# A change to a kernel

A Trainium2 kernel in raw Bass. Each change is traced through the code before it is run; then its result is given, and at the end why.

## The inputs

From the reference program:

~~~python
kernel_name = 'mk_audio_tower_d1_tok_audfeat256_r4_4c1b69'
~~~

The reference program's inputs, by name, type and shape:

~~~text
x: float32 [8, 4, 375]
L0_tok_W1: float32 [64, 4]
L0_tok_b1: float32 [64]
L0_tok_W2: float32 [64, 64]
L0_tok_b2: float32 [64]
L0_tok_W3: float32 [64, 4]
L0_tok_b3: float32 [64]
L0_tok_W4: float32 [64, 64]
L0_tok_b4: float32 [64]
L0_attn_edge_index: int32 [2, 16384]
L0_attn_edge_attr: float32 [16384, 3]
L0_attn_Wq: float32 [64, 64]
L0_attn_bq: float32 [64]
L0_attn_Wk: float32 [64, 64]
L0_attn_bk: float32 [64]
L0_attn_Wv: float32 [64, 64]
L0_attn_bv: float32 [64]
L0_attn_Wo: float32 [64, 64]
L0_attn_bo: float32 [64]
L0_attn_We: float32 [3, 8]
L0_attn_be: float32 [8]
L0_ffn_W_gat: float32 [64, 16]
L0_ffn_att_src: float32 [4, 4]
L0_ffn_att_dst: float32 [4, 4]
L0_ffn_b_gat: float32 [16]
L0_ffn_ln_gamma: float32 [16]
L0_ffn_ln_beta: float32 [16]
L0_ffn_W1: float32 [4, 64, 128]
L0_ffn_b1: float32 [4, 128]
L0_ffn_W2: float32 [4, 128, 64]
L0_ffn_b2: float32 [4, 64]
L0_ffn_edge_index: int32 [2, 262144]
~~~

## The kernel

This version passes the check below. Parts that the changes do not touch are left out, as marked.

~~~python
from contextlib import ExitStack
from itertools import chain
import numpy as np
import concourse.bass as bass
from concourse import mybir
F32 = mybir.dt.float32
F16 = mybir.dt.float16
BF16 = mybir.dt.bfloat16
I32 = mybir.dt.int32
ALU = mybir.AluOpType
ACT = mybir.ActivationFunctionType
AX = mybir.AxisListType.X
MAX_ALL = bass.bass_isa.ReduceOp.max
B, DIN, L, D = 8, 4, 375, 64
STEPS = 8
H, HD = 8, 8
M = B * L
P = 125
KT = L // P
NT = M // P
GH, EX = 4, 4
GF = GH * EX
HID = 2 * D
E_ATT = 16384
JA = E_ATT // 128
E_GAT = 262144
JG = E_GAT // 128
LAST = M - 1
EPS = 1e-5
NEG = -1e30
MAGIC = 12582912.0
CAP = 104
OWN_PARTS, OWN_KEEP = 8, 24
RANKS = 8
# ... lines 35 to 42 stand in the diff
GROUP = 64
PART, KEEP = 128, 24
REAL_PART, KEEP_REAL = 256, 24
N_REAL = JG // REAL_PART
REALS = N_REAL * KEEP_REAL
BELOW = M - 0.75
NOT_COUNTED = -65536.0
NPART = JG // PART
WIDE, MORE = 1024, 16
NWIDE = JG // WIDE
KEPT = NPART * KEEP + NWIDE * MORE
HOTS = KEPT // 16
LO, HI = 64, 47
HALF_IOTA = 192
FINDS = (L + 7) // 8
RES = 2 * GH + GF
Q_PART = (0, 0, 1, 0, 2, 1)
K_PART = (0, 1, 0, 2, 0, 1)
BIAS_ROW = 8 * len(Q_PART)
MAX_ROW = BIAS_ROW + 3
MAX_PARTS = 2
ONES_ROW = 3 * H
def constants():
    bf = mybir.dt.np(BF16)
    sel = np.zeros((128, 2, 3, 4, 128), np.float32)
    ext = np.zeros((128, 4, 128), np.float32)
    q_ones = np.zeros((128, 1), np.float32)
    for h in range(H):
        pair, base = h // 2, 64 * (h % 2)
        for c, (qp, kp) in enumerate(zip(Q_PART, K_PART)):
            for d in range(HD):
                sel[h * HD + d, 0, qp, pair, base + c * HD + d] = 1
                sel[64 + h * HD + d, 1, kp, pair, base + c * HD + d] = 1
# ... lines 76 to 87 left out
    return {
        "c_sel": sel.astype(bf), "c_ext": ext.astype(bf), "c_q_ones": q_ones,
# ... lines 90 to 94 left out
def graph_transformer_block(nc, x, w_step, w_in, w_mix, w_c,
# ... lines 96 to 100 left out
    with ctx:
        def sb(name, shape, dt=F32):
            return ctx.enter_context(nc.sbuf_tensor(name, shape, dt))
        def sem(name):
            return ctx.enter_context(nc.semaphore(name))
# ... lines 106 to 110 left out
        ps = ctx.enter_context(nc.psum_tensor("ps", [128, 8, 512], F32))
# ... lines 112 to 128 left out
        sel = sb("sel", [128, 2, 3, 4, 128], BF16)
# ... lines 130 to 132 left out
        eyeb = sb("eyeb", [128, 128], BF16)
# ... lines 134 to 260 left out
        over_i = sb("over_i", [1, 2], I32)
# ... lines 262 to 266 left out
        gate = sb("gate", [128, NT, EX])
# ... lines 268 to 274 left out
        yexp = view(0, 0, [NT, EX, D])
# ... lines 276 to 343 left out
        gat_read = sem("gat_read")
        tab_ready = sem("tab_ready")
        tab_out = sem("tab_out")
        lastrow_in = sem("lastrow_in")
        gathered = sem("gathered")
        gathered_mid = sem("gathered_mid")
        packed_in = sem("packed_in")
        extra_counted = sem("extra_counted")
        starts_done = sem("starts_done")
        lanes_ready = sem("lanes_ready")
        picks_done = sem("picks_done")
        pack_ready = sem("pack_ready")
        spread_ready = sem("spread_ready")
        spread_done = sem("spread_done")
        spread_read = sem("spread_read")
        ends_known = sem("ends_known")
        lists_ready = sem("lists_ready")
        hid_full = sem("hid_full")
        hid_ready = sem("hid_ready")
        y_full = sem("y_full")
        y_copied = sem("y_copied")
        exp_in = sem("exp_in")
        exp_out = sem("exp_out")
        res_ready = sem("res_ready")
        near_out = sem("near_out")
        middle_out = sem("middle_out")
        late_out = sem("late_out")
        ends_late = sem("ends_late")
# ... lines 372 to 378 stand in the diff
        flags_done = sem("flags_done")
        over_own = sem("over_own")
        over_ready = sem("over_ready")
        g_next = sem("g_next")
        g_raw_in = sem("g_raw_in")
        g_lists = sem("g_lists")
        g_gathered = sem("g_gathered")
        g_rows_in = sem("g_rows_in")
        g_ends_gathered = sem("g_ends_gathered")
        g_exp_in = sem("g_exp_in")
        g_exp_out = sem("g_exp_out")
        g_res = sem("g_res")
        g_res_out = sem("g_res_out")
        g_ends_in = sem("g_ends_in")
        ones_set = sem("ones_set")
        xT_ones_set = sem("xT_ones_set")
        cut = sem("cut")
        ncut = sem("ncut")
        rden_ready = sem("rden_ready")
        block = ctx.enter_context(nc.Block())
        class Own:
            def __init__(self, eng, own):
                self.eng, self.own, self.n = eng, own, 0
            def did(self, ins):
                ins.then_inc(self.own, 1)
                self.n += 1
            def settle(self):
                self.eng.wait_ge(self.own, self.n)
        def take(eng, s, n):
            eng.wait_ge(s, n)
            eng.sem_clear(s)
        def if_lists_overflowed(eng, body, at_end=None):
            eng.wait_ge(over_ready, 1)
            over = eng.value_load(over_i[0:1, 0:1], min_val=0, max_val=1)
            with eng.If(over > 0):
                with eng.Fori(0, E_GAT // GROUP) as i:
                    body(i)
                if at_end:
                    at_end()
        SOON = B - 2
# ... lines 419 to 428 stand in the diff
        TOK_ORDER = (0, 2, 4, 6, 1, 3, 5, 7)
        C_BANK, VAR_BANK = (0, 1, 3, 4), (5, 2, 5, 2)
        N_WEIGHTS = 11
        FIRST = [("qk", 0, 0), ("q0", 0, 0), ("k0", 0, 0), ("score", 0, 0), ("score", 1, 0), ("q1", 0, 0), ("k1", 0, 0),
                 ("score", 2, 0), ("q2", 0, 0), ("k2", 0, 0), ("score", 3, 0), ("q3", 0, 0), ("k3", 0, 0), ("score", 4, 0),
                 ("cut0", 0, 0), ("qk", 0, 1), ("v", 0, 0), ("rows0", 0, 0), ("rows1", 0, 0), ("score", 5, 0), ("max0", 0, 0), ("q0", 0, 1), ("k0", 0, 1),
                 ("score", 6, 0), ("q1", 0, 1), ("k1", 0, 1), ("score", 7, 0), ("q2", 0, 1), ("k2", 0, 1),
                 ("cut1", 0, 0), ("q3", 0, 1), ("k3", 0, 1), ("rows2", 0, 0), ("rows3", 0, 0)]
        ASIDE = [[("pv0", -1), ("qk", 2)], [("max1", 0), ("norm1", -1)], [("q0", 2), ("k0", 2)], [("cut0", 1), ("onT", -1), ("v", 1)],
                 [("pv1", 0), ("out", -1)], [("max0", 1), ("q1", 2), ("k1", 2)], [("norm0", 0), ("q2", 2), ("k2", 2)],
                 [("cut1", 1), ("q3", 2), ("k3", 2)]]
        row_at = []
        PRIVATE = ("score", "step", "cut0", "cut1", "extra")
        MADE_BY = {"norm0": "pv1", "norm1": "pv0", "onT": "norm1", "out": "onT"}
        def order(ahead, behind=1):
            seq = []
            for k in range(H):
                aside = [(kind, k, off) for kind, off in ASIDE[k]]
                extra = [("extra", k, 0)]
                seq.append(("step", k, 0))
                seq += extra + aside if k in (0, H // 2) else aside + extra
            if not ahead:
                seq += [("pv0", H, 0), ("norm1", H, 0), ("onT", H, 0), ("out", H, 0)]
            return [step for step in seq if -behind <= step[2] <= ahead]
        row_at += [[kind for kind, _, _ in FIRST if kind not in PRIVATE].index(f"rows{q}") for q in range(B // 2)]
        def shared(seq):
            return sum(kind not in PRIVATE for kind, _, _ in seq)
        N_FIRST, N_ZERO, N_TURN = shared(FIRST), shared(order(2, 0)), shared(order(2))
# ... lines 457 to 465 left out
        def bc(ap, axis, shape):
            return ap.unsqueeze(axis).to_broadcast(shape)
# ... lines 468 to 483 left out
        def _(sp):
# ... lines 485 to 493 left out
            for a, b_ in ((sel[:, :, :, :, :], c_sel), (ext[:, :, :], c_ext), (q_ones[:, :], c_q_ones),
                          (eyeb[:, :], c_eyeb), (qk_scale[:, :], c_scale)):
# ... lines 496 to 517 left out
            part_out(0, NEAR, near_out)
            sp.wait_ge(res_ready, 2)
            part_out(NEAR, SPLIT, middle_out)
# ... lines 521 to 525 left out
            part_out(SPLIT, CAP, late_out)
# ... lines 527 to 534 left out
            for half, t in enumerate((UPPER, LOWER)):
                sp.wait_ge(out_ready, half + 1)
# ... lines 537 to 539 left out
        def _(pool):
# ... lines 541 to 555 left out
            pool.wait_ge(xT_ones_set, 1)
            pool.wait_ge(edges_in, 32)
            pool.tensor_scalar(f_below, dst_i, -1.0, BELOW, ALU.mult, ALU.add).then_inc(counts_keyed, 1)
            pool.tensor_scalar(f_count, src_i, float(LAST), NOT_COUNTED, ALU.is_lt, ALU.mult).then_inc(counts_keyed, 1)
            pool.wait_ge(counts_keyed, 2)
            pool.tensor_tensor(f_count, f_count, f_below, ALU.add).then_inc(counts_keyed, 1)
            pool.wait_ge(counts_keyed, 3)
            gather_attributes()
            pool.wait_ge(keys_done, 1)
            constant_rows()
            pool.wait_ge(slots_ready, 1)
            pool.wait_ge(exchange_zeroed, 16)
            for c in range(CAP):
                pool.indirect_dma_start(
                    out=exchange, out_offset=bass.IndirectOffsetOnAxis(ap=slot_i[:, c:c + 1], axis=0),
                    in_=lane_list[:, c:c + 1], in_offset=None,
                    bounds_check=P * SLOTS - 1, oob_is_err=False).then_inc(scattered, 16)
            pool.wait_ge(scattered, 16 * CAP)
            pool.dma_start(own_tab[0:P, :], exchange.rearrange("(p s) a -> p (s a)", p=P)).then_inc(table_in, 16)
            def gather_rows(first, end, done):
                for c in range(first, end):
                    pool.indirect_dma_start(
                        out=got[:, c, :], out_offset=None, in_=node_rows,
                        in_offset=bass.IndirectOffsetOnAxis(ap=src_idx[:, c:c + 1], axis=0)).then_inc(done, 16)
            def gather_ends(first, end, done, table=edge_rows, idx=end_idx):
                for t in range(first, end):
                    pool.indirect_dma_start(
                        out=ends[:, t, :], out_offset=None, in_=table,
# ... lines 584 to 596 stand in the diff
            gather_ends(TOP, NT, ends_in, part_rows[0:P * NEAR, :], part_idx)
            pool.wait_ge(middle_out, 16)
            gather_ends(MID, TOP, ends_late, part_rows[0:P * SPLIT, :], part_idx)
            pool.wait_ge(late_out, 16)
            gather_ends(0, MID, ends_late, part_rows, part_idx)
            def landed(done, n, tell):
                pool.wait_ge(done, 16 * n)
                pool.dma_reset(range(done.num, done.num + 1))
                pool.sem_clear(done)
                pool.sem_inc(tell, 1)
            def group_rows(i):
                take(pool, g_lists, 1)
                gather_rows(0, GROUP, g_gathered)
                landed(g_gathered, GROUP, g_rows_in)
                take(pool, g_res_out, 16)
# ... lines 612 to 628 stand in the diff
                rows = slice(32 * (b // 2), 32 * (b // 2) + n)
                return rows, tok_x[rows, b, :]
            def add_input(b, stop):
                rows, x_rows = ones_and_x(b, 6)
                return pe.matmul(ps[:, b, 0:L], win[rows, :], x_rows, start=True, stop=stop)
            def turned(b, r):
                return b % 4 > 1 and r % 2 == 1
            def quarter(b, r, way):
                at = 64 * (way ^ turned(b, r - 1))
                to = 64 * (way ^ turned(b, r))
                return pe.matmul(ps[to:to + 64, b, 0:L], wstep[at:at + 64, at:at + 64],
                                 state[at:at + 64, b, 2 * way:2 * way + L], start=False, stop=True)
            pe.wait_ge(tok_in, 80)
            for b in TOK_ORDER:
                add_input(b, True).then_inc(tok_sum, 1)
            pe.wait_ge(state_zeroed, 1)
            pe.wait_ge(step_in, 16)
            for r in range(1, STEPS):
                for four in (0, 4):
                    for j in range(four, four + 4):
                        pe.wait_ge(tok_state, (r - 1) * B + (j + 1))
                        add_input(TOK_ORDER[j], False)
                    for j in (four, four + 2):
                        one, two = TOK_ORDER[j:j + 2]
                        for way in range(2):
                            for b in (one, two):
                                mm = quarter(b, r, way)
                                if way:
# ... lines 657 to 705 left out
            def pass_through(kind, par, half, i, b, made):
# ... lines 707 to 714 left out
                elif kind == "v":
# ... lines 716 to 718 left out
                elif kind in ("q0", "q1", "q2", "q3"):
# ... lines 720 to 723 left out
                    for part_ in range(3):
                        mm = pe.matmul(misc[:, 0:L], sel[0:64, 0, part_, pair, :], parts[0:64, part_, :],
# ... lines 726 to 728 left out
                        pe.matmul(beside[:, 0:L], sel[64:128, 1, part_, pair, :], parts[64:128, part_, :],
                                  start=(part_ == 0), stop=False)
                    mm = pe.matmul(beside[:, 0:L], ext[64:128, pair, :], biasT[64:128, :], start=False, stop=True)
                elif kind in ("max0", "max1"):
                    g = int(kind[3])
                    pe.wait_ge(negmax_ready, 2 * b + g + 1)
                    for k in range(KT):
                        mm = pe.matmul(misc[0:MAX_PARTS * H // 2, k * P:(k + 1) * P],
                                       nparts[0:P, g, k, :, :, :].rearrange("p w r c -> p (w r c)"),
                                       eyeb[0:P, 0:P], start=True, stop=True)
                elif kind in ("pv0", "pv1"):
# ... lines 740 to 745 left out
                elif kind in ("norm0", "norm1"):
# ... lines 747 to 749 left out
                elif kind in ("rows0", "rows1", "rows2", "rows3"):
                    for k in range(KT):
                        mm = pe.transpose(misc[0:P, k * 128:(k + 1) * 128], hT[:, int(kind[4]), k * P:(k + 1) * P], eye[:, :])
                elif kind == "onT":
# ... lines 754 to 756 left out
                elif kind == "out":
# ... lines 758 to 763 left out
            for k in range(KT):
                mm = pe.matmul(ps[64:64 + 3 * H, 7, k * P:(k + 1) * P], bparts[0:P, k, :, :].rearrange("p h c -> p (h c)"),
                               eyeb[0:P, 0:P], start=True, stop=True)
# ... lines 767 to 772 left out
            for kind, k, off in FIRST[1:]:
# ... lines 774 to 786 left out
                elif kind not in PRIVATE:
# ... lines 788 to 790 left out
            def turn(b, par, half, i, ahead, behind=1):
                made = {}
                for kind, k, off in order(ahead, behind):
# ... lines 794 to 803 left out
                                           qst[here:here + 64, par, pair, :], start=True, stop=True)
                            if t != 1:
                                mm.then_inc(scoreT_full, 1)
                            if ahead:
                                pe.wait_ge(max_done, (b + 1) * (KT * H) + (KT * (k - 1) + t + 1))
                                mm = pe.matmul(ps[0:P, t, 0:L], qst[there:there + 64, 1 - par, pair, t * P:(t + 1) * P],
                                               kst[there:there + 64, 1 - par, pair, :], start=True, stop=True)
                                mm.then_inc(score_full, 1)
                    elif kind not in PRIVATE:
                        if kind[0] != "k":
                            if kind == "pv0" and not off and not ahead:
                                pe.wait_ge(exp_done, 2 * B * H + 2)
                            pass_through(kind, (par + off) % 2, half, i, b + off, made)
                        made[kind] = i
                        i = i + 1
            turns(pe, turn)
            def gat(q):
                pe.wait_ge(pairs_ready, q + 1)
                for j in range(KT):
                    i = q * KT + j
                    mm = pe.matmul(ps[0:P, 7, i * 2 * GF:(i + 1) * 2 * GF], pairs[:, q, j * P:(j + 1) * P], wgat[:, :],
                                   start=True, stop=True)
                mm.then_inc(gat_done, 1)
            pe.wait_ge(even_free, (N_SHARED + 1) // 2)
            pe.wait_ge(odd_free, N_SHARED // 2)
            for q in range(B // 2):
                pe.wait_ge(xn_ready, 2 * q + 2)
                turn_xn(q)
# ... lines 832 to 837 stand in the diff
                pe.wait_ge(lanes_ready, 1)
                for k in range(PACKS):
                    mm = pe.matmul(ps[:, 4, 64 + 32 * k:64 + 32 * k + EXTRA + 2], lane_of[0:P, 128 * k:128 * k + 128],
                                   picks[0:P, :], start=True, stop=True)
# ... lines 842 to 847 stand in the diff
                half = EXTRA // 2
                for j in range(2):
                    for k in range(PACKS):
                        mm = pe.matmul(ps[0:P, 4 + j, 192:192 + half * (GF + GH)], lane_hot[:, k, 0:P],
                                       spread[:, k, j * half:(j + 1) * half, :].rearrange("p c f -> p (c f)"),
                                       start=(k == 0), stop=(k == PACKS - 1))
                mm.then_inc(spread_done, 1)
            pe.sem_inc(y_full, SLOTS_OF_HID)
            def histogram(i, slot, first=False, last=False):
                pe.wait_ge(hot_ready, i + 1)
                for j in range(0, 16, 2):
                    mm = pe.matmul(ps[0:2 * HI, 7, 0:2 * LO], hot_hi[:, slot, j:j + 2, :].rearrange("p j n -> p (j n)"),
                                   hot_lo[:, slot, j:j + 2, :].rearrange("p j n -> p (j n)"),
                                   start=(first and j == 0), stop=(last and j == 14))
                mm.then_inc(hist_done, 1)
            def two_hidden(n):
                q, e, _ = round_of(n)
                for w in range(2):
                    rows = slice(64 * w, 64 * w + 64)
                    pe.matmul(ps[:, (n + w) % SLOTS_OF_HID, 0:L], w1s[rows, e, :], pairs[rows, q, :],
                              start=True, stop=True).then_inc(hid_full, 1)
            def outputs(n):
                _, e, _ = round_of(n)
                pe.wait_ge(y_copied, n + 1)
                for k in range(KT):
                    mm = pe.matmul(ps[0:P, 4 + n % 2, k * D:(k + 1) * D], hid[:, n % SLOTS_OF_HID, k * P:(k + 1) * P], w2s[:, e, :],
                                   start=True, stop=True)
                mm.then_inc(y_full, 1)
# ... lines 876 to 878 left out
            pe.wait_ge(gat_read, 1)
            for n in range(ROUNDS):
                if n == SPREAD + 1:
# ... lines 882 to 885 left out
                if n == SPREAD + 1:
# ... lines 887 to 899 left out
        def _(act):
# ... lines 901 to 935 left out
            def passed(kind, par, half, i, b):
# ... lines 937 to 943 left out
                elif kind == "v":
# ... lines 945 to 948 left out
                elif kind in ("q0", "q1", "q2", "q3"):
# ... lines 950 to 952 left out
                elif kind in ("k0", "k1", "k2", "k3"):
                    act.wait_ge(misc_full, 2 * half + (i + 1))
                    act.activation(kst[:, par, int(kind[1]), :], ps[:, bank, 0:L], ACT.Copy).then_inc(free, 1)
                elif kind in ("max0", "max1"):
# ... lines 957 to 961 left out
                elif kind in ("pv0", "pv1"):
                    act.wait_ge(misc_full, 2 * half + (i + 1))
                    act.activation(oT[:, 1 if kind == "pv0" else 0, :], ps[:, bank, 0:L], ACT.Copy).then_inc(free, 1)
                elif kind in ("rows0", "rows1", "rows2", "rows3"):
# ... lines 966 to 971 left out
                elif kind == "onT":
# ... lines 973 to 995 left out
            def turn(b, par, half, i, ahead, behind=1):
                for kind, k, off in order(ahead, behind):
# ... lines 998 to 1012 left out
                    elif kind not in PRIVATE:
# ... lines 1014 to 1028 left out
            for n in range(ROUNDS):
                _, e, _ = round_of(n)
                act.wait_ge(hid_full, n + 1)
                act.wait_ge(y_full, n + 1)
                act.activation(hid[:, n % SLOTS_OF_HID, :], ps[:, n % SLOTS_OF_HID, 0:L], ACT.Gelu,
                               bias=b1s[:, e:e + 1]).then_inc(hid_ready, 1)
                for k, (at, c0, c1) in enumerate(((NEAR_EXP, 0, NEAR), (MID_EXP, NEAR, SPLIT), (LATE_EXP, SPLIT, CAP))):
                    if n == at:
                        exponentials(k + 1, expo[0:P, :, c0:c1, :], expo[0:P, :, c0:c1, :])
            def group_exponentials(i):
                take(act, g_exp_in, 1)
                act.activation(expo[0:P, :, :, :], expo[0:P, :, :, :], ACT.Exp).then_inc(g_exp_out, 1)
                take(act, g_exp_in, 1)
                act.activation(wts[0:P, 0:2, :, :], wts[0:P, 0:2, :, :], ACT.Exp).then_inc(g_exp_out, 1)
            def other_weights():
                act.activation(wts[0:P, 1:3, :, :], wts[0:P, 1:3, :, :], ACT.Exp).then_inc(g_exp_out, 1)
            def other_weights_again():
                take(act, g_exp_in, 1)
                other_weights()
            exponentials(4, wts[0:P, 1:3, :, :], wts[0:P, 1:3, :, :])
            if_lists_overflowed(act, group_exponentials, other_weights_again)
            def deviation(k, t):
                act.wait_ge(var_ready, 3 + k)
                act.activation(stat[0:P, 3, t], stat[0:P, 0, t], ACT.Sqrt, scale=1.0 / GF, bias=eps[0:P, 0:1]).then_inc(std_ready, 1)
            def weigh(t, first, end):
                n = t.stop - t.start
                for i in range(first, end):
                    e, j = i // n, t.start + i % n
                    act.activation(yexp[0:P, j, e, :], yexp[0:P, j, e, :], ACT.Copy, scale=gate[0:P, j, e:e + 1]).then_inc(act_weighed, 1)
            exponentials(5, wts[0:P, 0:2, UPPER, :], wts[0:P, 0:2, UPPER, :])
# ... lines 1059 to 1070 stand in the diff
        def _(v):
            own = Own(v, vec)
            did, settle = own.did, own.settle
            did(v.memset(state[:, :, 0:1], 0.0))
            v.memset(state[:, :, L + 1:L + 2], 0.0).then_inc(state_zeroed, 1)
            did(v.memset(eps[:, :], EPS))
            did(v.memset(flags[:, :], 0.0))
            did(v.memset(ones_of[:, :], 1.0))
            did(v.memset(biasT[:, :], 1.0))
            did(v.memset(adst_e[:, :, :], 0.0))
            for idx in (src_idx, end_idx, part_idx):
                did(v.memset(idx[:, :], 0))
            v.wait_ge(tgt_in, 80)
            for k in range(2):
                did(v.tensor_copy(search[:, k, 0:JA], tgt_i[:, :]))
            did(v.tensor_scalar(own_row[:, :], part[:, :], float(JA) / RANKS, float(JA), ALU.mult, ALU.add))
            did(v.tensor_scalar(lane_no[:, :], part[:, :], 1.0 / RANKS, None, ALU.mult))
            for k in range(PACKS):
                did(v.tensor_scalar(place_no[:, k:k + 1], part[:, :], 1.0 / RANKS, 128.0 * k - NOWHERE, ALU.mult, ALU.add))
            settle()
            for g in range(FINDS):
                k, n = divmod(8 * g, HALF_IOTA)
                did(v.max_index(found[:, 8 * g:8 * g + 8], iota[:, 8 * g:8 * g + 8], search[:, k, 0:JA + n + 8]))
            settle()
            did(v.tensor_scalar(edge_no[:, :], found[:, :], -1.0, own_row[:, 0:1], ALU.mult, ALU.add))
            settle()
            v.scalar_tensor_tensor(out=last_val[:, :], in0=found[:, :], scalar=float(JA), in1=edge_no[:, :],
                                   op0=ALU.is_lt, op1=ALU.mult).then_inc(vals_ready, 1)
# ... lines 1099 to 1359 left out
            def nearer_ends():
                at = s1[0:P, :, 0]
                did(v.tensor_scalar(over_cols[0:P, 3:4], part[0:P, :], float(NEAR) / RANKS, None, ALU.mult))
                did(v.tensor_scalar(over_cols[0:P, 4:5], part[0:P, :], float(SPLIT - 2 * NEAR) / RANKS, float((P - 1) * NEAR), ALU.mult, ALU.add))
                did(v.tensor_scalar(over_cols[0:P, 5:6], part[0:P, :], float(EXTRA + NEAR - SPLIT) / RANKS, float((P - 1) * (SPLIT - NEAR)),
                                    ALU.mult, ALU.add))
                did(v.tensor_scalar(at[:, TOP:NT], endf[0:P, 1, TOP:NT], float(NEAR - 1), None, ALU.min))
                did(v.tensor_scalar(at[:, MID:TOP], endf[0:P, 1, MID:TOP], float(SPLIT - 1), None, ALU.min))
                did(v.tensor_copy(at[:, 0:MID], endf[0:P, 1, 0:MID]))
                did(v.tensor_scalar(over_cols[0:P, 0:1], endf[0:P, 0, 0:1], -float(SPLIT), 0.0, ALU.add, ALU.max))
                did(v.tensor_copy(picks[0:P, 0:EXTRA], src_idx[0:P, SPLIT:CAP]))
# ... lines 1371 to 1374 left out
                did(v.tensor_scalar(in_middle, at, float(NEAR), over_cols[0:P, 4:5], ALU.is_ge, ALU.mult))
                did(v.tensor_scalar(in_last, at, float(SPLIT), over_cols[0:P, 5:6], ALU.is_ge, ALU.mult))
# ... lines 1377 to 1380 left out
                did(v.tensor_scalar(flags[0:P, 0:1], endf[0:P, 0, TOP:TOP + 1], float(NEAR), None, ALU.is_gt))
                did(v.tensor_scalar(flags[0:P, 1:2], endf[0:P, 0, MID:MID + 1], float(SPLIT), None, ALU.is_gt))
# ... lines 1383 to 1416 left out
            def spread_rows():
                v.wait_ge(packed_in, 16 * PACKS)
                wide4 = [128, PACKS, EXTRA, GF + GH]
                v.tensor_tensor(spread[:, :, :, :], bc(packed[:, :, :], 2, wide4), bc(col_hot[:, :, :], 3, wide4),
                                ALU.mult).then_inc(spread_ready, 1)
            def spread_in():
                v.wait_ge(spread_done, 1)
                half = EXTRA // 2
                for j in range(2):
                    did(v.tensor_copy(got[0:P, SPLIT + j * half:SPLIT + (j + 1) * half, :],
                                      ps[0:P, 4 + j, 192:192 + half * (GF + GH)].rearrange("p (c f) -> p c f", f=GF + GH)))
                settle()
                v.sem_inc(spread_read, 1)
# ... lines 1430 to 1444 left out
            def passed(kind, par, half, i, b):
# ... lines 1446 to 1448 left out
                elif kind in ("norm0", "norm1"):
# ... lines 1450 to 1457 left out
                elif kind == "out":
# ... lines 1459 to 1469 left out
            for kind, k, off in FIRST:
# ... lines 1471 to 1473 left out
                elif kind in ("cut0", "cut1"):
# ... lines 1475 to 1499 left out
            def turn(b, par, half, i, ahead, behind=1):
                for kind, k, off in order(ahead, behind):
                    if kind == "step" and ahead:
                        maxima((b + 1) * H + k, k + 1 - 2 * (k % 2), 0)
                    elif kind in ("cut0", "cut1"):
                        cut_maxima(int(kind[3]), b + off)
                    elif kind == "extra":
# ... lines 1507 to 1510 left out
                    elif kind not in PRIVATE:
# ... lines 1512 to 1536 left out
            v.tensor_tensor(gprod[0:P, :, :], hg, bc(vecs[0:P, 1, :], 1, r16), ALU.mult).then_inc(gat_read, 1)
            v.wait_ge(gat_read, 1)
# ... lines 1539 to 1560 left out
            def expert_output(n):
                q, e, w = round_of(n)
                v.wait_ge(y_full, n + SLOTS_OF_HID + 1)
                v.tensor_tensor(yexp[0:P, 2 * KT * q:2 * KT * (q + 1), e, :].rearrange("p (j w) d -> p w j d", w=2)[:, w],
# ... lines 1565 to 1633 left out
                    if f == GF // 2:
                        yield
                    did(v.tensor_tensor_scan(res[0:P, c, 2 * GH + f], decay[:, :, f // EX], msg[0:P, c, f],
                                             so_far(res[0:P, :, 2 * GH + f], 0.0), ALU.mult, ALU.add))
                settle()
            def ask_exp(n):
                v.sem_inc(exp_in, 1)
                v.wait_ge(exp_out, n)
            def part_sums(k, done, n, c0, c1):
                v.wait_ge(done, n)
                for step, _ in enumerate(edge_sums(c0, c1, lambda: v.wait_ge(exp_out, k))):
                    if step == 0:
                        settle()
                        v.sem_inc(exp_in, 1)
                    yield
                v.sem_inc(res_ready, 1)
            near = part_sums(1, gathered, 16 * NEAR, 0, NEAR)
            middle = part_sums(2, gathered_mid, 16 * (SPLIT - NEAR), NEAR, SPLIT)
            late = part_sums(3, spread_read, 1, SPLIT, CAP)
            targets = NT // 2
            segment_ends()
            nearer_ends()
            hot_group(0)
            lanes_of_places()
            sources_of_places()
            v.wait_ge(flags_done, 1)
            v.tensor_reduce(flag_row[0:1, 0:1], ps[0:1, 5, 0:128], AX, ALU.max).then_inc(over_own, 1)
            v.wait_ge(over_own, 1)
# ... lines 1662 to 1685 stand in the diff
                    v.tensor_copy(clampT[0:2 * HI, :], ps[0:2 * HI, 7, 0:2 * LO]).then_inc(counts_sunk, 1)
                elif n == FOLD + 1:
                    v.wait_ge(counts_folded, 1)
                    v.tensor_copy(counts[:, :], ps[0:HI, 7, 256:256 + LO]).then_inc(counts_ready, 1)
            for work in (middle, late):
                for _ in work:
                    pass
            v.wait_ge(counts_turned, 1)
            did(v.tensor_copy(clamped[0:P, :], ps[0:P, 7, 320:320 + NT]))
            settle()
            clamped_scores()
            other_sums(lambda: ask_exp(4))
            did(v.tensor_reduce(beta[0:P, :], vecs[0:P, 4, :].rearrange("p (h e) -> p e h", h=GH), AX, ALU.add))
            did(v.tensor_copy(wins[0:P, :, :], bc(iota[0:P, 0:EX], 1, [P, NT, EX])))
            settle()
            did(v.tensor_scalar(beta[0:P, :], beta[0:P, :], 1.0 / GH, None, ALU.mult))
            v.wait_ge(ends_in, 16 * (NT - TOP))
            settle()
            def ask_group_exp():
                settle()
                v.sem_inc(g_exp_in, 1)
                take(v, g_exp_out, 1)
            r4 = [P, NT, GH]
            def group_sums(i):
                v.sem_clear(vec)
                own.n = 0
                v.sem_inc(g_next, 1)
                take(v, g_raw_in, 32)
# ... lines 1714 to 1750 left out
                segment_ends()
                settle()
                v.sem_inc(g_lists, 1)
                target_scores(0, NT)
                take(v, g_rows_in, 1)
                for _ in edge_sums(0, CAP, ask_group_exp):
                    pass
                v.sem_inc(g_res, 1)
                take(v, g_ends_in, 1)
                g_real, g_max = gsq[0:P, :, 0:GH], gsq[0:P, :, GH:2 * GH]
                did(v.tensor_scalar(endf[0:P, 1, :], has_real[0:P, :], -1.0, -NEG, ALU.add, ALU.mult))
                settle()
                did(v.tensor_tensor(g_real, ends[0:P, :, 0:GH], bc(endf[0:P, 1, :], 2, r4), ALU.add))
                settle()
                did(v.tensor_tensor(g_max, g_real, acc[0:P, :, 0:GH], ALU.max))
                settle()
                did(v.tensor_tensor(wts[0:P, 0, :, :], acc[0:P, :, 0:GH], g_max, ALU.subtract))
                did(v.tensor_tensor(wts[0:P, 1, :, :], g_real, g_max, ALU.subtract))
                settle()
                did(v.tensor_copy(acc[0:P, :, 0:GH], g_max))
                ask_group_exp()
                did(v.tensor_tensor(wts[0:P, 1, :, :], wts[0:P, 1, :, :], bc(has_real[0:P, :], 2, r4), ALU.mult))
                settle()
                for part_, k in ((acc, 0), (ends, 1)):
                    did(v.tensor_tensor(part_[0:P, :, GH:2 * GH], part_[0:P, :, GH:2 * GH], wts[0:P, k, :, :], ALU.mult))
                    did(v.tensor_tensor(by_head(part_[0:P, :, 2 * GH:RES]), by_head(part_[0:P, :, 2 * GH:RES]),
                                        bc(wts[0:P, k, :, :], 3, [P, NT, GH, EX]), ALU.mult))
                settle()
# ... lines 1779 to 1786 stand in the diff
                did(v.memset(clamped[0:P, :], 0.0))
                settle()
                did(v.memset(acc[0:P, :, 0:GH], NEG))
                settle()
                with v.Fori(0, E_GAT // GROUP) as i:
                    group_sums(i)
                v.sem_clear(vec)
                own.n = 0
                did(v.tensor_copy(ends[0:P, :, :], acc[0:P, :, :]))
                did(v.memset(has_real[0:P, :], 1.0))
                settle()
                clamped_scores()
                other_sums(ask_group_exp)
                v.sem_inc(vec, counted - own.n)
            own.n = counted
            def finish(k, t):
                n = t.stop - t.start
                some4, some16, some44 = [P, n, GH], [P, n, GF], [P, n, GH, EX]
                real, top, other = e_real[:, t, :], e_clamp[:, t, :], mask[:, t, :]
                did(v.tensor_tensor(real, ends[0:P, t, 0:GH], bc(endf[0:P, 1, t], 2, some4), ALU.add))
                settle()
                did(v.tensor_tensor(top, other, real, ALU.max))
                settle()
                for m, e_ in enumerate((real, other)):
                    did(v.tensor_tensor(wts[0:P, m, t, :], e_, top, ALU.subtract))
                settle()
                v.sem_inc(exp_in, 1)
                v.wait_ge(exp_out, 5 + 2 * k)
# ... lines 1815 to 1842 left out
                sc = s2[0:P, t, :]
                did(v.tensor_tensor(s1[0:P, t, :], s1[0:P, t, :], bc(stat[0:P, 1, t], 2, some4), ALU.mult))
                settle()
                did(v.scalar_tensor_tensor(out=sc, in0=s1[0:P, t, :], scalar=1.0 / GH, in1=bc(beta[0:P, :], 1, some4),
                                           op0=ALU.mult, op1=ALU.add))
                settle()
                did(v.tensor_reduce(stat[0:P, 0, t], sc, AX, ALU.max))
                settle()
                v.tensor_tensor(gate[0:P, t, :], sc, bc(stat[0:P, 0, t], 2, some4), ALU.subtract).then_inc(exp_in, 1)
                for d in range(1, EX):
                    did(v.tensor_tensor(pairs_won[0:P, d - 1, t, 0:EX - d], sc[:, :, 0:EX - d], sc[:, :, d:EX], ALU.is_ge))
                for d in range(1, EX):
                    won = pairs_won[0:P, d - 1, t, 0:EX - d]
                    settle()
                    did(v.tensor_tensor(wins[0:P, t, 0:EX - d], wins[0:P, t, 0:EX - d], won, ALU.add))
                    settle()
                    did(v.tensor_tensor(wins[0:P, t, d:EX], wins[0:P, t, d:EX], won, ALU.subtract))
                settle()
                did(v.tensor_scalar(s3[0:P, t, :], wins[0:P, t, :], 2.0, None, ALU.is_ge))
                settle()
                v.wait_ge(exp_out, 6 + 2 * k)
                did(v.tensor_tensor(gate[0:P, t, :], gate[0:P, t, :], s3[0:P, t, :], ALU.mult))
                settle()
                did(v.tensor_reduce(stat[0:P, 0, t], gate[0:P, t, :], AX, ALU.add))
                settle()
                did(v.reciprocal(stat[0:P, 1, t], stat[0:P, 0, t]))
                settle()
                v.tensor_tensor(gate[0:P, t, :], gate[0:P, t, :], bc(stat[0:P, 1, t], 2, some4), ALU.mult).then_inc(gates_ready, 1)
# ... lines 1871 to 1897 stand in the diff
            L0_attn_edge_index, L0_attn_edge_attr, L0_attn_Wq, L0_attn_bq, L0_attn_Wk, L0_attn_bk, L0_attn_Wv,
            L0_attn_bv, L0_attn_Wo, L0_attn_bo, L0_attn_We, L0_attn_be, L0_ffn_W_gat, L0_ffn_att_src,
            L0_ffn_att_dst, L0_ffn_b_gat, L0_ffn_ln_gamma, L0_ffn_ln_beta, L0_ffn_W1, L0_ffn_b1, L0_ffn_W2,
            L0_ffn_b2, L0_ffn_edge_index):
    cat = np.concatenate
    z = np.zeros((D, D), np.float32)
    step = cat([cat([L0_tok_W2.T, z], 1), cat([z, L0_tok_W2.T], 1)], 0)
    one_half = cat([L0_tok_W1.T, L0_tok_b1[None], L0_tok_b2[None]], 0)
    wv = np.zeros((D + 1, H, HD + 1), np.float32)
    wv[:D, :, :HD] = L0_attn_Wv.reshape(D, H, HD)
    wv[D, :, :HD] = L0_attn_bv.reshape(H, HD)
    wv[D, :, HD] = 1
    w_in, w_c = np.zeros((128, 2 * D), np.float32), np.zeros((128, D), np.float32)
    for q in range(B // 2):
        w_in[32 * q:32 * q + 6] = cat([one_half, one_half], 1)
        w_c[32 * q:32 * q + 7] = cat([L0_tok_W3.T, L0_tok_b3[None], L0_tok_b4[None], L0_tok_b4[None]], 0)
    w1 = cat([L0_ffn_W1, L0_ffn_W1], 1)
    return {
        "x": cat([x, np.ones((B, 3, L), np.float32)], 1),
        "w_step": step,
        "w_in": w_in,
        "w_mix": cat([L0_tok_W4.T, L0_tok_W4.T], 0),
        "w_c": w_c,
        "att_tgt": L0_attn_edge_index[1].reshape(128, JA)[:, ::-1],
        "att_attr": L0_attn_edge_attr,
        "w_qk": cat([cat([L0_attn_Wq, L0_attn_bq[None]], 0), cat([L0_attn_Wk, L0_attn_bk[None]], 0)], 1),
        "w_v": wv.reshape(D + 1, (HD + 1) * H),
        "w_o": cat([L0_attn_Wo, L0_attn_bo[None]], 0),
# ... lines 1926 to 1951 left out
~~~

## The check

Each version is built for the chip and then run in the instruction-level simulator with its race detector on. The run must end, and the outputs must be finite and agree with the reference within bounds. A version can fail by a data race, a semaphore race, a deadlock, NaN or inf, wrong values, a read of memory that it has not written, or a refusal by the build. The simulator fills memory that was never written with NaN and refuses most reads of bytes that still belong to an earlier tile.

## Change 1, to the kernel above

~~~diff
--- before.py
+++ after.py
@@ -35,8 +35,8 @@
 SLOTS = 128 * RANKS
 SRC_BITS, TILE_BITS = 12, 5
 SKIP = float(P * SLOTS + 72000)
-NEAR, SPLIT = 60, 76
-TOP, MID = 11, 7
+NEAR, SPLIT = 56, 76
+TOP, MID = 12, 7
 EXTRA = CAP - SPLIT
 PACKS = 2
 NOWHERE = 1000.0
@@ -372,7 +372,6 @@
         ends_in = sem("ends_in")
         gates_ready = sem("gates_ready")
         act_weighed = sem("act_weighed")
-        pool_weighed = sem("pool_weighed")
         out_ready = sem("out_ready")
         out_done = sem("out_done")
         flags_ready = sem("flags_ready")
@@ -419,10 +418,11 @@
         ROUNDS_AHEAD = 3
         PIECES = {2: (2, 0, 0, 1, 2, 0, 1, 0), 1: (1, 0, 1, 1, 3, 1, 1, 0), 0: (3, 3, 3, 3, 3, 3, 3, 3)}
         ROUNDS = B * EX
-        SPREAD = 21
-        NEAR_EXP, MID_EXP, LATE_EXP = SPREAD + 4, SPREAD + 8, SPREAD + 10
+        NEAR_AT, SPREAD, MID_AT, LATE_AT = 17, 20, 24, 28
+        NEAR_EXP, MID_EXP, LATE_EXP = NEAR_AT + 4, MID_AT + 4, 30
         FOLD = 27
         SLOTS_OF_HID = 4
+        UNREAD = 14
         UPPER, LOWER = slice(TOP, NT), slice(0, TOP)
         N_UPPER, N_LOWER = NT - TOP, TOP
         N_CONSTS = 5
@@ -584,13 +584,12 @@
                         in_offset=bass.IndirectOffsetOnAxis(ap=idx[:, t:t + 1], axis=0)).then_inc(done, 16)
             pool.wait_ge(lists_ready, 1)
             pool.wait_ge(tab_out, 16)
-            gather_rows(0, NEAR - 4, gathered)
+            gather_rows(0, NEAR, gathered)
             pool.wait_ge(pack_ready, 1)
             for k in range(PACKS):
                 pool.indirect_dma_start(
                     out=packed[:, k, :], out_offset=None, in_=node_rows,
                     in_offset=bass.IndirectOffsetOnAxis(ap=pack_idx[:, k:k + 1], axis=0)).then_inc(packed_in, 16)
-            gather_rows(NEAR - 4, NEAR, gathered)
             gather_rows(NEAR, SPLIT, gathered_mid)
             pool.wait_ge(ends_known, 1)
             pool.wait_ge(near_out, 16)
@@ -612,17 +611,6 @@
                 gather_ends(0, NT, g_ends_gathered)
                 landed(g_ends_gathered, NT, g_ends_in)
             if_lists_overflowed(pool, group_rows)
-            def weigh(e, t):
-                pool.tensor_tensor(yexp[0:P, t, e, :], yexp[0:P, t, e, :], bc(gate[0:P, t, e], 2, [P, t.stop - t.start, D]),
-                                   ALU.mult).then_inc(pool_weighed, 1)
-            pool.wait_ge(gates_ready, 1)
-            weigh(3, UPPER)
-            weigh(2, UPPER)
-            pool.wait_ge(pool_weighed, 2)
-            pool.tensor_tensor(yexp[0:P, UPPER, 3, :], yexp[0:P, UPPER, 3, :], yexp[0:P, UPPER, 2, :], ALU.add).then_inc(pool_weighed, 1)
-            pool.wait_ge(gates_ready, 2)
-            weigh(3, LOWER)
-            weigh(2, LOWER)
         @block.tensor
         def _(pe):
             def ones_and_x(b, n):
@@ -832,6 +820,9 @@
                 if q:
                     gat(q - 1)
             gat(B // 2 - 1)
+            def unread(n):
+                for k in range(n):
+                    pe.matmul(ps[:, 7, 0:384], eyeb[:, :], sel[:, k % 2, :, 0, :], start=True, stop=True)
             def place_extras():
                 pe.wait_ge(extra_counted, 1)
                 pe.matmul(ps[0:P, 4, 0:1], below_me[0:P, 0:P], over_cols[0:P, 0:1], start=True, stop=True).then_inc(starts_done, 1)
@@ -842,6 +833,8 @@
                 mm.then_inc(picks_done, 1)
                 pe.wait_ge(flags_ready, 1)
                 pe.matmul(ps[0:1, 5, 0:128], flags[:, 3:4], eye[:, :], start=True, stop=True).then_inc(flags_done, 1)
+                pe.wait_ge(gat_read, 1)
+                unread(UNREAD)
             def spread_extras(n):
                 pe.wait_ge(spread_ready, 1)
                 pe.wait_ge(y_copied, n + 2)
@@ -1059,12 +1052,12 @@
             deviation(0, UPPER)
             exponentials(6, gate[0:P, UPPER, :], gate[0:P, UPPER, :])
             act.wait_ge(gates_ready, 1)
-            weigh(UPPER, 0, 3)
+            weigh(UPPER, 0, 9)
             exponentials(7, wts[0:P, 0:2, LOWER, :], wts[0:P, 0:2, LOWER, :])
-            weigh(UPPER, 3, 16)
+            weigh(UPPER, 9, 24)
             deviation(1, LOWER)
             exponentials(8, gate[0:P, LOWER, :], gate[0:P, LOWER, :])
-            weigh(UPPER, 16, 2 * N_UPPER)
+            weigh(UPPER, 24, 3 * N_UPPER)
             act.wait_ge(gates_ready, 2)
             weigh(LOWER, 0, 2 * N_LOWER)
         @block.vector
@@ -1662,24 +1655,27 @@
             v.tensor_scalar(over_i[0:1, 0:1], flag_row[0:1, 0:1], 0.0, None, ALU.is_gt).then_inc(over_ready, 1)
             v.wait_ge(over_ready, 1)
             v.sem_inc(y_copied, 2)
+            over = v.value_load(over_i[0:1, 0:1], min_val=0, max_val=1)
             for n in range(ROUNDS):
                 expert_output(n)
                 if n + 1 < HOTS:
                     hot_group(n + 1)
                 if n < targets:
                     target_scores(2 * n, 2 * n + 2)
-                if n == SPREAD:
-                    spread_rows()
+                if n == NEAR_AT:
                     next(near)
-                    spread_in()
-                elif n == SPREAD + 1:
+                elif n == NEAR_AT + 1:
                     for _ in near:
                         pass
-                elif n == SPREAD + 4:
+                elif n == SPREAD:
+                    spread_rows()
+                elif n == SPREAD + 1:
+                    spread_in()
+                elif n == MID_AT:
                     next(middle)
-                elif SPREAD + 5 <= n < SPREAD + 8:
+                elif MID_AT < n < LATE_AT:
                     next(middle, None)
-                elif n >= SPREAD + 8:
+                elif n >= LATE_AT:
                     next(late, None)
                 if n == HOTS:
                     v.wait_ge(hist_done, HOTS)
@@ -1779,8 +1775,6 @@
                 did(v.tensor_tensor(acc[0:P, :, GH:RES], acc[0:P, :, GH:RES], ends[0:P, :, GH:RES], ALU.add))
                 settle()
             counted = own.n
-            v.wait_ge(over_ready, 1)
-            over = v.value_load(over_i[0:1, 0:1], min_val=0, max_val=1)
             with v.If(over > 0):
                 v.wait_ge(ends_late, 16 * TOP)
                 did(v.memset(acc[0:P, :, :], 0.0))
@@ -1871,27 +1865,30 @@
             def add(e, t):
                 return v.tensor_tensor(h[0:P, t, :], h[0:P, t, :], yexp[0:P, t, e, :], ALU.add)
             finish(0, UPPER)
+            v.wait_ge(gates_ready, 1)
+            for j in range(TOP, NT):
+                did(v.scalar_tensor_tensor(out=h[0:P, j, :], in0=yexp[0:P, j, 3, :], scalar=gate[0:P, j, 3:4],
+                                           in1=h[0:P, j, :], op0=ALU.mult, op1=ALU.add))
             v.wait_ge(ends_late, 16 * TOP)
             finish(1, LOWER)
-            v.wait_ge(act_weighed, N_UPPER)
-            did(add(0, UPPER))
             settle()
-            v.wait_ge(act_weighed, 2 * N_UPPER)
-            did(add(1, UPPER))
+            for e in range(2):
+                v.wait_ge(act_weighed, (e + 1) * N_UPPER)
+                did(add(e, UPPER))
+                settle()
+            v.wait_ge(act_weighed, 3 * N_UPPER)
+            add(2, UPPER).then_inc(out_ready, 1)
+            v.wait_ge(gates_ready, 2)
+            for e in (2, 3):
+                did(v.tensor_tensor(yexp[0:P, LOWER, e, :], yexp[0:P, LOWER, e, :], bc(gate[0:P, LOWER, e], 2, [P, N_LOWER, D]), ALU.mult))
+            for e in (2, 3, 0):
+                settle()
+                if e == 0:
+                    v.wait_ge(act_weighed, 3 * N_UPPER + N_LOWER)
+                did(add(e, LOWER))
             settle()
-            v.wait_ge(pool_weighed, 3)
-            add(3, UPPER).then_inc(out_ready, 1)
-            v.wait_ge(act_weighed, 2 * N_UPPER + N_LOWER)
-            did(add(0, LOWER))
-            settle()
-            v.wait_ge(pool_weighed, 4)
-            did(add(3, LOWER))
-            settle()
-            v.wait_ge(act_weighed, 2 * N_UPPER + 2 * N_LOWER)
-            did(add(1, LOWER))
-            settle()
-            v.wait_ge(pool_weighed, 5)
-            add(2, LOWER).then_inc(out_ready, 1)
+            v.wait_ge(act_weighed, 3 * N_UPPER + 2 * N_LOWER)
+            add(1, LOWER).then_inc(out_ready, 1)
 _ARGS = ("x", "w_step", "w_in", "w_mix", "w_c", "att_tgt", "att_attr", "w_qk", "w_v", "w_o", "w_e",
          "w_gat", "att_vec", "w1", "b1", "b2", "w2", "gat_src", "gat_dst")
 def layouts(x, L0_tok_W1, L0_tok_b1, L0_tok_W2, L0_tok_b2, L0_tok_W3, L0_tok_b3, L0_tok_W4, L0_tok_b4,
~~~

### Trace

1. Hunks in order.
- Constants: `NEAR` 60 to 56 and `TOP` 11 to 12; `SPLIT` 76, `MID` 7 and `EXTRA` 28 stay.
- Semaphore `pool_weighed` goes.
- Rounds: `NEAR_AT, SPREAD, MID_AT, LATE_AT = 17, 20, 24, 28`, exponentials at 21, 28 and 30, `UNREAD = 14`.
- Pool: one gather of 56 columns before the packed gather; `weigh` removed.
- PE: `unread` writes bank 7, columns 0:384, after `gat_read`.
- ACT: `weigh(UPPER, ...)` covers three experts.
- Vector: `value_load` hoisted; `spread_rows` in round 20 and `spread_in` in round 21.
- Vector tail: expert 3, and expert 2 of `LOWER`, weighed on Vector, new `act_weighed` counts.

2. Are the list offsets still right? `over_cols` 4 carries lane*(76-112) + 124*56. Added to lane*56 + at, it gives 125*56 + lane*20 + (at-56), the middle row. Column 5 carries lane*(28+56-76) + 124*20, which reaches 125*76 + lane*28 + (at-76). If target 12 of a lane ends beyond 56, `flags[0:P, 0:1]` selects the overflow path. The offsets close.

3. Do the gather counts agree? `gathered` reaches 16*56, and `part_sums(1, gathered, 16 * NEAR, 0, NEAR)` waits for that. `gathered_mid` gets 20 transfers against `16 * (SPLIT - NEAR)`. `ends_in` gets 12 and `ends_late` gets 5+7 = 12, which equals `TOP`. They agree.

4. `unread`: `sel[:, k % 2, :, 0, :]` is [128, 3, 128], 384 bf16 columns, and the stationary operand is `eyeb`. Both are loaded whole by DMA, and 384 fp32 fit one bank. The old bank 7 data are the gat results, 12*32 = 384 columns. Could Vector still be reading them? PE first waits `flags_ready`, fed after `nearer_ends`, and then `gat_read`, which the read of `hg` increments. The later histogram opens with `start=(first and j == 0)`. PE writes to PSUM land in issue order, so the scratch values do not survive into the counts. No fault shows.

5. `value_load` on Vector follows `v.wait_ge(over_ready, 1)`, after the write of `over_i`. The later removed wait was on the same semaphore, which nothing printed clears. This closes.

6. Near sums: round 17 raises `exp_in`; round 18 waits `exp_out` 1, done by ACT in round 21. ACT needs `y_full` 22, i.e. outputs(17), since the start value is 4. Vector in round 18 has already passed `expert_output(18)`, which waits 23. `hid_full` 22 comes from two_hidden(20), and the old pair (22, 25) had the same distance and parity. Middle: round 25 waits for ACT round 28, which needs `y_full` 29, i.e. outputs(24), already done. The placement of `two_hidden` is left out; an advance of 3 rounds fits.

7. Spread: what did the old order need? Old Vector, round 21: `expert_output(21)`, `spread_rows()`, `next(near)`, `spread_in()`, all before `expert_output(22)`. PE acts under `if n == SPREAD + 1`, n = 22. `spread_extras` waits `y_copied` n+2 = 24, which is the initial 2 plus 22 copies if each `expert_output` adds one, as `y_copied, n + 1` in `outputs` implies. It then writes banks 4 and 5 from column 192. The call's place is left out, but the first `if n == SPREAD + 1` opens the PE round, so the call likely stands before outputs(22).

8. What held outputs(22) back while old `spread_in` read bank 4? `outputs(22)` writes bank 4 + 22%2 = 4, and its `y_copied` wait of 23 is met already. The Trainium skill's PSUM page says accesses by two engines to one bank and quadrant collide, even in disjoint columns. As that version passes, PE must wait for the read between the spread matmuls and outputs(22). The second `if n == SPREAD + 1` sits after the first, and `v.sem_inc(spread_read, 1)` is the signal that follows the read. The body is left out, but with the call before outputs(22) the printed lines leave room for no other ordering there.

9. Run the new order with SPREAD = 20. Vector round 20: `expert_output(20)` brings `y_copied` to 23, then `spread_rows()` raises `spread_ready`. Vector round 21 begins with `expert_output(21)`, waiting `y_full` 21+4+1 = 26. The start gives 4 and each outputs(n) one, so 26 needs outputs(21).

10. PE at n = 21: `spread_extras(21)` passes at `y_copied` 23 and raises `spread_done`. Then, by step 8, PE waits for `spread_read` before outputs(21). `spread_read` is raised only at the end of `spread_in()`, which Vector issues after `expert_output(21)`. Vector waits for outputs(21), and PE waits for Vector. Can ACT break this? ACT only adds `hid_ready`; nothing else adds to `y_full`. The cycle stays closed.

11. Could the PE wait stand after outputs(21) instead? Then the old version would have had outputs(22) and `spread_in` on bank 4 unordered. With no wait at all, the new outputs(22) needs only `y_copied` 23 and could meet `spread_in` on bank 4, a race. Neither alternative is consistent with a passing old kernel and a clean new one.

12. The tail, briefly. `N_UPPER` = 12, so ACT issues 36 upper and 24 lower increments. Vector waits 12, 24, 36, 48 and 60, which match expert order. Removed Pool waits guarded only Pool products; Vector now makes them itself, under `gates_ready`, except expert 2 of `UPPER`, which ACT weighs and Vector adds after its `act_weighed` wait, with `settle()` between dependent adds. `scalar=gate[0:P, j, 3:4]` is a [P, 1] operand. No fault appears.

13. Weighing: the arithmetic, the scratch matmuls and the tail hold. Moving `spread_in` behind `expert_output(21)` reverses it against the unchanged PE order. The forecast is a hang in round 21, with a bank 4 race as the lesser possibility if the hidden wait differs.

Verdict before the run: it deadlocks (chance of passing: 17 in 100).

### Result

The version deadlocked.

~~~text
DeadlockException: Deadlock detected!
simulate(): machine quiescent with 11 timeline(s) still parked — deadlock:
  Core 0: PE waits for DVE, DVE waits for PE.
  The program has branches, so an instruction said to be still to come may never run.
  Core 0: PE is stuck at I-3264 (EventSemaphore, just before kernel.py:866): spread_read (Sem180) is 0 and must be >= 1. DVE I-5956 (EventSemaphore, just before kernel.py:1557) would add 1, but comes 5 instructions after I-5948, where DVE is stuck.
  Core 0: DVE is stuck at I-5948 (TensorTensor, kernel.py:1557): y_full (Sem185) is 25 and must be >= 26. PE I-3267 (Matmult, kernel.py:866) would add 1, but comes 3 instructions after I-3264, where PE is stuck; 10 more instructions would add to it.
  Core 0: SP is stuck at I-121 (DMACopy, kernel.py:516): res_ready (Sem189) is 1 and must be >= 2. DVE I-6022 (EventSemaphore, just before kernel.py:1557) would add 1, but comes 52 instructions after I-5948, where DVE is stuck; 1 more instruction would add to it.
  Core 0: ACT is stuck at I-4379 (Activ
~~~

## Trying a fix

Step 10 found it: PE stands at `spread_read` 0, needing 1; DVE stands in `expert_output(21)` at `y_full` 25, needing 26. `spread_in()` must precede `expert_output(21)`; ending round 20 with it restores the order PE expects and keeps the new round numbers.

~~~diff
--- before.py
+++ after.py
@@ -1670,5 +1670,4 @@
                 elif n == SPREAD:
                     spread_rows()
-                elif n == SPREAD + 1:
                     spread_in()
                 elif n == MID_AT:
~~~

In round 20 `y_copied` is 23 after `expert_output(20)`, so `spread_extras(21)` can run on banks 4 and 5, raise `spread_done`, and get `spread_read` before outputs(21). Likely nothing in the left-out PE lines of n = 21 needs a later Vector round. The remaining risk is a fault the hang hid: the middle and late sums moved one round earlier, changing parity against `two_hidden`, and the new tail has not run yet. Their counts close, so a pass is expected. Chance of passing: 86 in 100.

The patched version passed the check.

The run confirms that the hang is gone and that the middle and late sums and the new tail pass in that order; the patched version was not run on a chip. The patch cures the fault. It gives up the separate round for `spread_in()`, so `hot_group(22)` no longer stands between the two calls. The head of round 21, before `expert_output(21)`, would serve too. The forecast guessed at left-out PE lines.

## Why change 1 failed

The rule comes from the message, since the PE lines that hold this wait are left out: PE waits for `spread_read` before it issues the next `outputs`, so Vector must raise that semaphore before it asks for that output. In the first kernel `spread_rows()`, `next(near)` and `spread_in()` all ran in round 21, before `expert_output(22)`.

A chip would hang too: the engines have separate instruction streams synchronised only through semaphores, as the Trainium skill's architecture page states, and these two waits cannot be met.

The trace in hindsight. The trace's forecast was right, and steps 9 and 10 decided it.

Steps 7 and 8 inferred, from left-out PE lines, that the spread matmuls and a wait on `spread_read` precede `outputs`; the message confirms the wait and its place before the next Matmult on `y_full`. The alternatives in step 11, no wait or a later one, fall with it. Step 10's remark that ACT only adds `hid_ready` is too narrow: ACT also runs the exponentials that Vector awaits through `exp_out`. They add to neither `y_full` nor `spread_read`, so the cycle stands.

Step 6's near half is supported by `res_ready` standing at 1. Its middle half and the tail of step 12 were not reached in the failing run; the patched version keeps those lines and passes. The bank 4 race named as a lesser possibility in step 13 was not reported, and the patched version shows none.

To carry over. When a change splits a produce-and-consume pair across two rounds of a loop shared by two engines, check whether the engine that waits for the consume signal supplies, only after that wait, something that the consumer now waits for before it raises the signal.
